# A change to a kernel

A Trainium2 kernel in raw Bass. Each change is traced through the code before it is run; then its result is given, and at the end why.

## The inputs

From the reference program:

~~~python
kernel_name = 'mk_seq_preln_d4_jaxref_r8_7c16f6'
~~~

The reference program's inputs, by name, type and shape:

~~~text
L0_attn_x: float32 [8, 512, 128]
L0_attn_W1: float32 [128, 384]
L0_attn_b1: float32 [384]
L0_attn_W2: float32 [128, 128]
L0_attn_b2: float32 [128]
L0_ffn_macro_w: float32 [128, 4]
L0_ffn_micro_w: float32 [4, 128, 2]
L0_ffn_gate_w: float32 [8, 128, 256]
L0_ffn_up_w: float32 [8, 128, 256]
L0_ffn_down_w: float32 [8, 256, 128]
L1_attn_w_qkv: float32 [128, 384]
L1_attn_b_qkv: float32 [384]
L1_attn_w_proj: float32 [128, 128]
L1_attn_b_proj: float32 [128]
L1_ffn_router_w: float32 [128, 8]
L1_ffn_w1: float32 [8, 128, 512]
L1_ffn_b1: float32 [8, 512]
L1_ffn_w2: float32 [8, 512, 128]
L1_ffn_b2: float32 [8, 128]
L2_attn_W_qkv: float32 [384, 128]
L2_attn_W_o: float32 [128, 128]
L2_ffn_w_gate: int32 [384, 128]
L2_ffn_w_up: int32 [384, 128]
L2_ffn_w_down: int32 [128, 384]
L3_attn_wq: float32 [128, 128]
L3_attn_w_down: float32 [128, 64]
L3_attn_wk_up: float32 [64, 128]
L3_attn_wv_up: float32 [64, 128]
L3_attn_wo: float32 [128, 128]
L3_ffn_gate_w: float32 [128, 8]
L3_ffn_w1: float32 [8, 128, 512]
L3_ffn_b1: float32 [8, 512]
L3_ffn_w2: float32 [8, 512, 128]
L3_ffn_b2: float32 [8, 128]
~~~

## The kernel

This version passes the check below. Parts that the changes do not touch are left out, as marked.

~~~python
from contextlib import ExitStack
import numpy as np
import concourse.bass as bass
from concourse import mybir
F32 = mybir.dt.float32
BF16 = mybir.dt.bfloat16
U16 = mybir.dt.uint16
I32 = mybir.dt.int32
U32 = mybir.dt.uint32
ALU = mybir.AluOpType
ACT = mybir.ActivationFunctionType
AX = mybir.AxisListType
B, T, D, H, HD = 8, 512, 128, 16, 8
# ... lines 14 to 19 left out
COLS = {}
def _layout():
    at = 0
    for name, n in [
# ... lines 24 to 27 left out
        ("f2_room", 174), ("cos", 512), ("sin", 512), ("l1_q", 128), ("l1_kv", 256), ("l1_bkv", 256), ("l1_bq", 1),
# ... lines 29 to 31 left out
    ]:
        COLS[name] = (at, n)
# ... lines 34 to 36 left out
NW0 = COLS["f2_room"][0]
class Seat:
    def __init__(self, eng):
        self.eng, self.known = eng, {}
    def wait_ge(self, sem, value):
        if value > self.known.get(sem.name, 0):
            self.known[sem.name] = value
            self.eng.wait_ge(sem, value)
class Steps:
    def __init__(self, sem):
        self.sem, self.now = sem, 0
# ... lines 48 to 53 left out
def lanes(pieces, gap):
    order = {}
    for engine in ("PE", "DVE", "ACT", "POOL", "SP"):
        rows = [(at[engine] + gap * b, k, name, b) for k, (name, at) in enumerate(pieces) if engine in at for b in range(B)]
# ... lines 58 to 61 left out
BLK3 = [(t, kt) for t in range(4) for kt in range(t + 1)]
STEPS0 = [
    ("l0a_s", dict(DVE=0.03, POOL=10.64)),
    ("l0a_n", dict(PE=8.18, DVE=3.8, ACT=0, POOL=26.89)),
    ("l0_q", dict(PE=13.08, ACT=5.2)),
    ("l0_kv", dict(PE=16.09, DVE=18.97)),
    ("l0_sc0", dict(PE=18.15, DVE=20.98)),
    ("l0_st", dict(PE=21.86, DVE=22.8)),
    ("l0_sc1", dict(PE=20.66, DVE=22.42)),
    ("l0_o", dict(PE=26.08, ACT=18.88)),
    ("l0_pj", dict(PE=28.12, DVE=29.57)),
    ("l0f_s", dict(DVE=29.94, POOL=40.17)),
    ("l0f_n", dict(PE=35.47, DVE=36.18, ACT=27.47)),
    ("l0t_r", dict(PE=38.01, DVE=39.18, ACT=28.61)),
    ("l0t_m", dict(DVE=40.96)),
# ... lines 77 to 83 stand in the diff
PACE0 = [x for x in ORDER0["PE"] if x[0] in ("l0a_n", "l0_q", "l0_kv", "l0_st", "l0_o", "l0_pj", "l0f_n")]
AHEAD0 = 6
FOURS, PAIRS, ONES = 3, 10, 7
PLAN3 = "4 2 1 2 2 1 2 4 1 2 2 1 2 4 1 2 1 2 2 1".split()
def plan3():
    tiles, col, wnum, seen = [], [], [], {"4": 0, "2": 0, "1": 0}
    for n, kind in enumerate(PLAN3):
        k = seen[kind]
        seen[kind] += 1
        at = {"4": [k, FOURS + k], "2": [2 * FOURS + k], "1": [2 * FOURS + PAIRS + k]}[kind]
# ... lines 94 to 107 left out
def sequences(texts):
    order = {}
    for engine, text in texts.items():
        seen, rows = {}, []
        for word in text.split():
            name, _, times = word.partition("*")
            for _ in range(int(times or 1)):
                rows.append((name, seen.get(name, 0)))
                seen[name] = seen.get(name, 0) + 1
        order[engine] = rows
    return order
ORDER1 = sequences({
    "PE": """
        g0_t*2 g0_up*2 g0_d g0_t*2 g0_d g0_up*2 g0_d g0_t g0_up g0_t*2 g0_d g0_up g0_d g0_up g0_d g0_t g0_up g0_d*2 g0_t l1a_n g0_t g0_up g0_t
        l1_kv l1_q g0_d g0_up l1_st l1a_n g0_t g0_up g0_d l1_q l1_o g0_up l1_tr l1_kv g0_d l1_pj g0_t l1_st l1a_n g0_d g0_up l1_q g0_t l1_o
        l1f_n g0_d g0_up l1_kv l1t_r g0_t l1_tr l1a_n l1t_c g0_t l1_pj g0_d g0_up l1_st l1_q l1f_n g0_d l1_o l1_kv l1_tr l1t_r g0_t g0_up
        g0_t*2 l1_pj l1t_c l1a_n l1_st g0_d l1_q g0_up l1f_n l1_o g0_d l1_kv l1_tr l1t_r g0_up l1_pj l1a_n l1t_c g0_d g0_up l1_q l1_st l1_kv
        l1_o l1f_n g0_d l1t_r l1_tr l1_pj l1a_n l1t_c l1_st l1_q l1_o l1_kv l1_tr l1f_n l1t_r l1_st l1_pj l1t_c l1a_n l1_o l1_q l1_kv l1_tr
        l1f_n l1t_r l1_pj l1t_c l1_st l1_o l1f_n l1t_r l1_tr l1_pj l1t_c l1f_n l1t_r l1t_c
    """,
    "DVE": """
        g0_up*2 g0_d*2 g0_up*2 g0_d f2_on g0_up g0_d*2 g0_up*2 l1_add l1a_s g0_d g0_up g0_d*2 g0_up l1_add l1_kv l1a_s l1_qf l1_kf g0_up l1_st
        g0_d g0_up g0_d l1_add l1_o l1a_s g0_up l1_kv l1_qf l1_kf l1_pj l1f_s g0_d*2 l1_st g0_up l1_o l1_add l1_qf l1a_s g0_d g0_up l1_kv
        l1t_r l1t_m l1_kf l1t_w l1t_e l1t_c l1_pj l1f_s g0_d l1_add g0_up l1a_s l1_st l1t_i l1_o g0_d l1_kv l1t_r l1t_m l1_qf l1_kf l1t_w
        g0_up l1_pj l1f_s l1t_e l1t_c l1t_i l1_st l1_add g0_d l1a_s g0_up l1_o g0_d l1_kv l1t_r l1t_m l1t_w l1_qf l1_kf g0_up l1_add l1_pj
        l1a_s l1t_e l1t_c l1f_s g0_up l1_st g0_d l1t_i l1_kv l1_o l1t_r l1t_m l1t_w l1_qf l1_pj l1_kf g0_d l1f_s l1t_e l1t_c l1_st l1t_i l1_o
        l1_kv l1_add l1a_s l1_qf l1_kf l1t_r l1t_m l1t_w l1_st l1_pj l1f_s l1t_e l1t_c l1t_i l1_o l1_kv l1t_r l1t_m l1_pj l1f_s l1_qf l1_kf
        l1t_w l1t_e l1t_c l1_st l1t_i l1_o l1t_r l1t_m l1_pj l1f_s l1t_w l1t_e l1t_c l1t_i l1t_r l1t_m l1t_w l1t_e l1t_c l1t_i
    """,
    "ACT": """
        g0_t*2 g0_up*2 g0_d g0_t*2 g0_d g0_up*2 g0_d g0_t*2 g0_up g0_d g0_t g0_d g0_up*2 g0_t g0_d g0_up g0_d l1a_y g0_d g0_t*2 l1a_n g0_up
        l1_q l1_qe l1_ke g0_d g0_up l1a_y g0_t*2 l1a_n g0_up g0_d l1_q g0_up l1_qe l1_tr l1a_y l1_ke g0_t l1a_n g0_d*2 g0_up l1f_y l1_q l1f_n
        g0_t l1_qe g0_d g0_up l1a_y l1_ke l1_tr g0_t l1a_n l1t_w g0_d g0_t g0_up l1f_y l1_q l1f_n g0_d l1a_y l1_tr g0_t l1_qe l1_ke g0_up g0_t
        l1t_w l1a_n g0_d l1f_y g0_up l1_q l1a_y g0_d l1f_n l1_qe l1_ke l1_tr g0_t g0_up l1t_w l1a_n g0_up g0_d l1_q l1f_y l1f_n g0_d l1_qe
        l1_tr l1_ke l1t_w l1a_y l1a_n l1_q l1f_y l1_qe l1f_n l1_tr l1_ke l1t_w l1a_y l1a_n l1_q l1f_y l1_qe l1f_n l1_ke l1_tr l1t_w l1f_y
# ... lines 143 to 150 stand in the diff
    """,
})
STEPS2 = [
    ("l2_get", dict(SP=-130)),
    ("l2_add", dict(DVE=57)),
    ("l2a_s", dict(DVE=72.71, POOL=70.88)),
    ("l2a_n", dict(PE=151.7, DVE=82.44, ACT=165.54)),
    ("l2_q", dict(PE=158.28, ACT=167.41)),
    ("l2_p1", dict(ACT=168.11, POOL=147.15)),
    ("l2_p2", dict(ACT=184.74, POOL=160.76, SP=0)),
# ... lines 161 to 165 left out
    ("l2_n1", dict(POOL=206.4)),
# ... lines 167 to 181 left out
    ("l2f_s", dict(DVE=261.78, POOL=236.28)),
    ("l2f_n", dict(PE=270.43, DVE=263.51, ACT=267.1)),
# ... lines 184 to 187 left out
    ("l3a_s", dict(DVE=272.51, POOL=263.11)),
    ("l3a_n", dict(PE=276.53, DVE=276.73, ACT=277.51)),
    ("l3_q", dict(PE=277.31, DVE=277.67, POOL=273.75)),
    ("l3_lat", dict(PE=277.39, ACT=283.14)),
    ("l3_k", dict(PE=277.81, DVE=277.75, POOL=277.33)),
    ("l3_p1", dict(ACT=291.12, POOL=279.64)),
    ("l3_p2", dict(ACT=296.47, POOL=281.42, SP=102.74)),
# ... lines 195 to 217 left out
    ("l3_n1", dict(POOL=325.32)),
# ... lines 219 to 241 left out
    ("l3_t2", dict(PE=395.97, DVE=388.65)),
    ("l3_t3", dict(PE=408.37, DVE=399.77)),
    ("l3_u", dict(PE=413.83, ACT=410.31)),
    ("l3_j", dict(PE=415.4, DVE=412.56)),
    ("l3f_s", dict(DVE=415.88, POOL=411.08)),
    ("l3f_n", dict(PE=425.92, DVE=421.17, ACT=431.55)),
    ("l3t_r", dict(PE=437.22, DVE=431.84)),
    ("l3t_m", dict(DVE=437.73)),
    ("l3t_w", dict(DVE=442.27, ACT=461.47)),
# ... lines 251 to 259 stand in the diff
         "l1a_n": 1, "l1_q": 1, "l1_kv": 1, "l1_st": 1, "l1_o": 1, "l1_tr": 1, "l1_pj": 1,
         "l2a_n": 1, "l2_q": 1, "l2_v": 1, "l2_n2": 1, "l2f_n": 1, "l2f_0": 1, "l2f_1": 1, "l2f_2": 1, "l2f_o": 1,
         "l3a_n": 1, "l3_q": 1, "l3_lat": 1, "l3_k": 1, "l3_v": 1, "l3_n2": 1}
for _t in ("l0", "l1", "l3"):
    UNITS |= {_t + "f_n": 1, _t + "t_r": 1, _t + "t_c": 1}
for _t in ("l2", "l3"):
    UNITS |= {f"{_t}_t{_i}": 1 for _i in range(4)} | {_t + "_u": 1, _t + "_j": 1}
UNITS |= {f"l2_m{_t}": 2 for _t in range(4)} | {f"l2_e{_t}": 2 for _t in range(4)}
UNITS |= {f"l3_m{_k}": 1 for _k in range(len(MAX3))} | {f"l3_e{_k}": 2 for _k in range(len(BLK3))}
FILL = (ORDER0["PE"] + ORDER1["PE"] + [("m1_up", e) for e in range(NEXP)]
        + ORDER2["PE"] + [("g3_up", s) for s in range(SLOTS[3])])
LN = ("l0a_n", "l0f_n", "l1a_n", "l1f_n", "l2a_n", "l2f_n", "l3a_n", "l3f_n")
XT_READ = {"l0a_n": ("l0_q", "l0_kv"), "l0f_n": ("l0t_r",), "l1a_n": ("l1_q", "l1_kv"), "l1f_n": ("l1t_r",), "l2a_n": ("l2_q", "l2_v"),
           "l2f_n": ("l2f_0", "l2f_1", "l2f_2"), "l3a_n": ("l3_q", "l3_lat"), "l3f_n": ("l3t_r",)}
LNSET = {"l0a_n": (0, 0), "l1a_n": (0, B), "l2a_n": (0, 2 * B), "l0f_n": (1, 0), "l1f_n": (1, B), "l2f_n": (1, 2 * B),
         "l3a_n": (2, 0), "l3f_n": (3, 0)}
TAIL0 = {"l0f_n": 0, "l1f_n": B, "l3f_n": 2 * B}
# ... lines 277 to 279 left out
def tail_no(name, b):
    return TAIL0[name] + b
def count_units():
    out, at, uses = {}, {3: 0, 4: 0}, [0] * 4
    for name, b in FILL:
        ring = 4 if name[:2] == "l0" else 3
        for k in range(UNITS.get(name, 0)):
            u = k if name == "m1_up" else at[ring] % ring
            out[name, b, k] = (u, uses[u])
            at[ring] += name != "m1_up"
            uses[u] += 1
    return out
UNIT = count_units()
SEMS = (["bar", "cst_in", "later_in", "zero0", "zero1", "zero3", "w1_in", "f2_in", "b2_in", "rows_in", "out_done",
         "pe_step", "dve_step", "act_step", "pool_step", "hb_clear",
         "bias_done", "stk0", "stk1", "max_row0", "max_row1",
         "pv0", "pv1", "og_out0", "og_out1",
         "logits_on", "hot", "tsub", "texp", "slots", "scatter0", "scatter1", "y0_in", "y1_in", "mixed",
         "tab", "pattern", "g_half", "gx0", "gx1", "gx2", "gx3", "gw0", "gw1", "gw2", "gw3", "turned", "gT", "g_act", "g_down", "g_y", "g_tok",
         "y_out0", "y_out1", "y_out2", "y_out3", "rope", "tanh", "padded", "q1_neg", "k1_neg", "q1_exp", "k1_exp", "q1_in", "q1_on", "k1_on",
         "mx0", "mx1", "m_tok", "y1_rows", "m_turn", "mT", "m_down", "m_out0", "m_out1", "m_y"]
        + [f"{n}{k}" for n in ("stats", "rstd", "xn_done") for k in range(4)]
        + [f"{n}{k}" for n in ("hi", "rest", "mid", "low", "max_hi", "max_mid", "max_low") for k in range(2)]
        + [f"x_in{b}" for b in range(8)] + [f"filled{u}" for u in range(4)] + [f"drained{u}" for u in range(4)])
def build(nc, inp, out):
    with ExitStack() as ctx:
        def sb(name, shape, dt=F32):
            return ctx.enter_context(nc.sbuf_tensor(name, shape, dt))
        PE, V, A, G, S = nc.tensor, nc.vector, nc.scalar, nc.gpsimd, nc.sync
        sem = {n: ctx.enter_context(nc.semaphore(n)) for n in SEMS}
        filled = [sem[f"filled{u}"] for u in range(4)]
        drained = [sem[f"drained{u}"] for u in range(4)]
        stk, pvd, og_out, max_row = [[sem[f"{n}{i}"] for i in range(2)] for n in ("stk", "pv", "og_out", "max_row")]
        stats, rstd_on, xn_done = [[sem[f"{n}{k}"] for k in range(4)] for n in ("stats", "rstd", "xn_done")]
        hi, rest, mid, low, max_hi, max_mid, max_low = [[sem[f"{n}{k}"] for k in range(2)]
                                                        for n in ("hi", "rest", "mid", "low", "max_hi", "max_mid", "max_low")]
        zero_sem = {k: sem[f"zero{k}"] for k in NZERO}
        gx, gw, y_out = [[sem[f"{n}{i}"] for i in range(4)] for n in ("gx", "gw", "y_out")]
        mxs, m_out, scat = [[sem[f"{n}{i}"] for i in range(2)] for n in ("mx", "m_out", "scatter")]
        X = sb("X", [128, NT, D])
        XT = sb("XT", [128, 2, 576])
        W = sb("W", [128, NW])
        Q2 = sb("Q2", [128, 8, T], BF16)
        K2 = sb("K2", [128, 8, 576], BF16)
        Q3 = [sb(f"Q3_{i}", [128, 8, T], BF16) for i in range(2)]
        K3 = [sb(f"K3_{i}", [128, 8, T], BF16) for i in range(2)]
        msp = [sb(f"msp{l}", [128, 3, 64], BF16) for l in range(2)]
        mT = [sb(f"mT{l}", [64, 3, 128], BF16) for l in range(2)]
        tco = sb("tco", [128, 4, 4, D])
        Vp = [sb(f"Vp{i}", [128, 8, H, 16]) for i in range(2)]
        MW = sb("MW", [128, 8192])
        qf = [sb(f"qf{i}", [128, T]) for i in range(2)]
# ... lines 332 to 342 left out
        hb2 = sb("hb2", [128, 3, T])
        mx = [sb(f"mx{i}", [128, 2, 8, 4]) for i in range(2)]
        rden = sb("rden", [128, 4 * H])
        cb = sb("cb", [128, 864], BF16)
        rt = sb("rt", [128, 1024])
        xr = [sb(f"xr{i}", [128, 4, 132]) for i in range(3)]
        hota = sb("hota", [128, NT, 8])
        gate = sb("gate", [128, NT])
        sidu = sb("sidu", [128, NT], U32)
        gidu = sb("gidu", [128, NT], U32)
        run = sb("run", [128, 8])
        tab = sb("tab", [128, 3, 23])
        toku = sb("toku", [128, 4, 2], U32)
# ... lines 356 to 362 stand in the diff
        def w(name):
            o, n = COLS[name]
            return W[:, o:o + n]
        ident = w("ident")
        identb = cb[:, 0:128]
        def dram(name, shape):
            return nc.dram_tensor(name, shape, F32, kind="Internal").ap()
        xs = {0: dram("xs0", (4 * 4096 + TS, 132)), 1: dram("xs1", (8192, 132)), 3: dram("xs3", (8 * 4096 + TS, 132))}
        ys = {0: dram("ys0", (4097 + 8 * 128, 128)), 1: dram("ys1", (4097 + 8 * 128, 128)), 3: out}
        IDC, NOBODY = 128, 65536.0
        zf = hb2[:, :, :].rearrange("p j t -> p (j t)")
# ... lines 374 to 385 left out
            u, n = UNIT[key[0], key[1], k]
            return u, n, ps[:, 2 * u:2 * u + 2, :].rearrange("p a n -> p (a n)")
        def after(key, k=0):
            u, n = UNIT[key[0], key[1], k]
            return n + 1
        def filled_of(key, k=0):
            return filled[UNIT[key[0], key[1], k][0]]
        def drained_of(key, k=0):
            return drained[UNIT[key[0], key[1], k][0]]
# ... lines 395 to 405 stand in the diff
        qflat = [Q3[i][:, :, :].rearrange("p s t -> p (s t)").bitcast(F32) for i in range(2)]
        kflat = [K3[i][:, :, :].rearrange("p s t -> p (s t)").bitcast(F32) for i in range(2)]
        l0_qm = [qflat[i].rearrange("p (j t) -> p j t", j=4) for i in range(2)]
        l0_kt = [kflat[i][:, 0:512] for i in range(2)]
        l0_S = [kflat[i][:, 512:1408].rearrange("p (c d) -> p c d", c=7) for i in range(2)]
        l0_oT = [tmpA[:, 1024 + 512 * i:1536 + 512 * i] for i in range(2)]
        vpad = [Vp[i][:, :, :, :].rearrange("p c h e -> p (c h e)").rearrange("p (t g j e) -> p t g j e", t=4, g=4, j=4) for i in range(2)]
        def v_dense(i, t, lo, hi):
            v = vpad[i][lo:hi, t, :, :, :]
            return bass.AP(tensor=v.tensor, offset=v.offset, ap=[list(v.ap[0]), [128, 4], [40, 4], [1, 8]])
        def l0_P(i, r, half):
            k = 4 * i + 2 * r + half
# ... lines 418 to 432 left out
        yg1 = hb2[:, 0, :].rearrange("p (t d) -> p t d", t=4)
# ... lines 434 to 436 left out
        f2o = COLS["l0_kv"][0]
        f2 = W[:, f2o:f2o + 1152]
# ... lines 439 to 461 left out
        def gviews(L):
# ... lines 463 to 468 left out
            if L == 0:
                ysb = [xp[k // 2][:, 2 * (k % 2):2 * (k % 2) + 2, :] for k in range(4)]
            else:
                ysb = [qf[k // 2][:, 256 * (k % 2):256 * (k % 2) + 256].rearrange("p (u d) -> p u d", u=2) for k in range(4)]
            return wts, hts, xst, xsT, ysb
        wts0, hts0, xst0, xsT0, ysb0 = gviews(0)
        put0 = [len(range(k, SLOTS[0], 4)) for k in range(4)]
        SLOT0 = {0: 0, 3: SLOTS[0]}
        RING0 = {L: [0 if L == 0 else len(range(k, SLOTS[0], 4)) for k in range(4)] for L in (0, 3)}
        def put3(s):
            return 32 * len(range(s % 4, SLOTS[0], 4)) + 16 * sum(TILES3[k] for k in range(s % 4, s, 4))
        def xr_clear(e, key):
# ... lines 481 to 487 stand in the diff
                e.wait_ge(filled_of(old), after(old))
        def pe_program(e):
            e = Seat(e)
            bars = 0
            def barrier():
                nonlocal bars
                bars += 1
                PE.drain().then_inc(sem["bar"], 1)
                e.wait_ge(sem["bar"], 5 * bars)
            def warm(n):
                for _ in range(n):
                    PE.matmul(ps[:, 7, :], ident, W[:, 0:512], start=True, stop=True, skip_group_check=True)
# ... lines 500 to 520 left out
            def count(L, b):
                u, n, p = unit((f"l{L}t_c", b))
                E = 4 if L == 0 else 8
                hot = hota[:, 4 * b:4 * b + 4, 0:E]
                e.wait_ge(sem["hot"], tail_no(f"l{L}f_n", b) + 1)
                e.wait_ge(drained[u], n)
                PE.matmul(p[:, 0:4 * E], w("causal"), hot, start=True, stop=True)
                PE.matmul(p[:, 512:512 + 4 * E], w("ones"), hot, start=True, stop=True).then_inc(filled[u], 1)
# ... lines 529 to 562 left out
            for name, b in ORDER0["PE"]:
# ... lines 564 to 579 left out
                elif name == "l0_st":
# ... lines 581 to 583 left out
                    for c in range(1, 8):
                        t, half = divmod(c, 2)
                        o = p[:, 128 * (c - 1):128 * c]
                        for tt in range(t):
                            m = PE.matmul(o, ktok[i][:, tt, :], v_dense(i, tt, 0, 128), start=(tt == 0), stop=(tt == t - 1 and not half))
                        if half:
                            m = PE.matmul(o, ktok[i][0:64, t, :], v_dense(i, t, 0, 64), start=(t == 0), stop=True)
                    m.then_inc(filled[u], 1)
                elif name in ("l0_sc0", "l0_sc1"):
                    r = int(name[5])
                    e.wait_ge(drained_of(("l0_q", b)), after(("l0_q", b)))
                    for half in range(2):
                        u, n, p = unit((name, b), half)
# ... lines 597 to 608 left out
                elif name == "l0_o":
                    u, n, p = unit((name, b))
                    e.wait_ge(drained_of(("l0_st", b)), after(("l0_st", b)))
                    for r in range(2):
                        for half in range(2):
                            skey = (f"l0_sc{r}", b)
                            e.wait_ge(drained_of(skey, half), after(skey, half))
# ... lines 616 to 676 left out
            for name, b in ORDER1["PE"]:
# ... lines 678 to 686 left out
                elif name == "l1_q":
# ... lines 688 to 690 left out
                    PE.matmul(p[:, 0:512], w("l1_q"), xt, start=True, stop=True).then_inc(filled[u], 1)
# ... lines 692 to 735 left out
            def m_turn(x):
                e.wait_ge(mxs[x % 2], 16 * (x // 2 + 1))
# ... lines 738 to 768 left out
            for name, b in ORDER2["PE"]:
# ... lines 770 to 787 left out
                elif name[:4] == "l2_m":
                    t = int(name[4])
                    for half in range(2):
                        u, n, p = unit((name, b), half)
# ... lines 792 to 799 left out
                        for s in range(4):
                            for r in range(4):
                                at = 128 * t + 32 * r
                                for k in range(2):
                                    m = PE.matmul(p[32 * r:32 * r + 32, 512 * k + 96 * s:512 * k + 96 * s + 96],
                                                  Q2[64 * k:64 * k + 64, 4 * half + s, at:at + 32], K2[64 * k:64 * k + 64, 4 * half + s, at:at + 96],
# ... lines 806 to 809 left out
                elif name[:4] == "l2_e":
                    t = int(name[4])
                    for half in range(2):
                        u, n, p = unit((name, b), half)
# ... lines 814 to 821 left out
                        for c in range(2):
                            at = 128 * t + 64 * c
                            for s in range(4):
                                for k in range(2):
                                    o = 512 * k + 256 * c + 64 * s
                                    m = PE.matmul(p[:, o:o + 64], K2[64 * k:64 * k + 64, 4 * half + s, at:at + 128], Q2[64 * k:64 * k + 64, 4 * half + s, at:at + 64],
                                                  start=False, stop=True, tile_position=(64 * k, 0), skip_group_check=True)
                        m.then_inc(filled[u], 1)
                elif name[:4] == "l2_o":
                    t = int(name[4])
                    ekey = (f"l2_e{t}", b)
                    for half in range(2):
                        e.wait_ge(drained_of(ekey, half), after(ekey, half))
# ... lines 835 to 843 left out
                    m.then_inc(pvd[0], 1)
# ... lines 845 to 850 left out
                elif name in ("l2f_0", "l2f_1", "l2f_2"):
                    j = int(name[4])
                    u, n, p = unit((name, b))
                    xt = xt_of("l2f_n", b)
# ... lines 855 to 857 left out
                elif name == "l2f_o":
# ... lines 859 to 862 left out
                    for t in range(4):
                        for j in range(3):
                            m = PE.matmul(p[:, 128 * t:128 * t + 128], hb2[:, j, 128 * t:128 * t + 128], f2[:, 768 + 128 * j:896 + 128 * j],
                                          start=(j == 0), stop=(j == 2))
                    m.then_inc(filled[u], 1)
                elif name == "l3_lat":
                    u, n, p = unit((name, b))
                    xt = xt_of("l3a_n", b)
# ... lines 871 to 897 left out
                elif name[:4] == "l3_e":
                    t, kt = BLK3[int(name[4])]
                    e.wait_ge(max_row[1], 96 * (b + 1))
                    for half in range(2):
                        u, n, p = unit((name, b), half)
                        e.wait_ge(drained[u], n)
                        for s in range(4):
                            for k in range(2):
                                o = 512 * k + 128 * s
                                m = PE.matmul(p[:, o:o + 128], K3[i][64 * k:64 * k + 64, 4 * half + s, 128 * kt:128 * kt + 128],
                                              Q3[i][64 * k:64 * k + 64, 4 * half + s, 128 * t:128 * t + 128], start=True, stop=True,
                                              tile_position=(64 * k, 0), skip_group_check=True)
                        m.then_inc(filled[u], 1)
                elif name[:4] == "l3_b":
                    k = int(name[4])
                    t, kt = BLK3[k]
                    ekey = (f"l3_e{k}", b)
                    for half in range(2):
                        e.wait_ge(drained_of(ekey, half), after(ekey, half))
# ... lines 917 to 924 left out
                    m.then_inc(pvd[1], 1)
# ... lines 926 to 929 left out
            e.wait_ge(og_out[1], 4 * B)
# ... lines 931 to 970 left out
        def dve_program(e):
# ... lines 972 to 981 left out
            x_at = {b: (sem[f"x_in{b}"], 16) for b in range(B)}
# ... lines 983 to 1024 left out
            def best(L, b):
                z = tl_of(L, b)
                E = 4 if L == 0 else 8
                rkey = (f"l{L}t_r", b)
                src, hot = lgs[z][:, :, 0:E], hota[:, 4 * b:4 * b + 4, 0:E]
                t0, top, r2 = rbs[z][:, 0, :, 0:E], rss[z][:, 0, :], rss[z][:, 1, :]
                e.wait_ge(drained_of(rkey), after(rkey))
                if L == 0:
                    e.wait_ge(sem["logits_on"], b + 1)
                own.end(V.tensor_reduce(out=top, in_=src, axis=AX.X, op=ALU.max))
                settled()
                own.end(V.tensor_tensor(out=t0, in0=src, in1=bc(top, 2, [128, 4, E]), op=ALU.is_equal))
# ... lines 1037 to 1041 left out
                V.tensor_tensor(out=hot, in0=t0, in1=bc(r2, 2, [128, 4, E]), op=ALU.is_equal).then_inc(sem["hot"], 1)
            def weights(L, b):
# ... lines 1044 to 1047 left out
                E = 4 if L == 0 else 8
                hot = hota[:, 4 * b:4 * b + 4, 0:E]
                sl = slice(4 * b, 4 * b + 4)
                xr_clear(e, fkey)
                if L == 0:
# ... lines 1053 to 1062 left out
                    e.wait_ge(sem["hot"], tail_no(*fkey) + 1)
                    settled()
                    own.end(V.tensor_tensor(out=d, in0=d, in1=hot, op=ALU.mult))
# ... lines 1066 to 1074 left out
                else:
                    V.tensor_tensor(out=rb[:, 1, :, :], in0=lg[:, :, 0:8], in1=bc(rs[:, 0, :], 2, [128, 4, 8]),
                                    op=ALU.subtract).then_inc(sem["tsub"], 1)
# ... lines 1078 to 1080 left out
            def gates(L, b):
# ... lines 1082 to 1085 left out
                e.wait_ge(sem["texp"], tail_no(f"l{L}f_n", b) - B + 1)
# ... lines 1087 to 1089 left out
            def counted(L, b):
                z = tl_of(L, b)
                rb = rbs[z]
                E = 4 if L == 0 else 8
# ... lines 1094 to 1107 left out
            def index(L, b):
                z = tl_of(L, b)
                rs, rb = rss[z], rbs[z]
                E = 4 if L == 0 else 8
                ckey = (f"l{L}t_c", b)
                sl = slice(4 * b, 4 * b + 4)
                hot = hota[:, sl, 0:E]
                v = rb[:, 5, :, 0:E]
                e.wait_ge(drained_of(ckey), after(ckey))
                if L == 1:
                    kp = rb[:, 6, :, :]
                    own.end(V.tensor_tensor(out=kp, in0=v, in1=bc(w("lim"), 1, [128, 4, 8]), op=ALU.is_lt))
                    settled()
                    own.end(V.tensor_tensor(out=kp, in0=kp, in1=hot, op=ALU.mult))
                    settled()
                    own.end(V.tensor_reduce(out=rs[:, 3, :], in_=kp, axis=AX.X, op=ALU.add))
                    own.end(V.tensor_tensor(out=v, in0=v, in1=kp, op=ALU.mult))
                    settled()
                    own.end(V.tensor_reduce(out=rs[:, 4, :], in_=v, axis=AX.X, op=ALU.add))
                    own.end(V.tensor_tensor(out=gate[:, sl], in0=gate[:, sl], in1=rs[:, 3, :], op=ALU.mult))
                    own.end(V.tensor_scalar(out=rs[:, 5, :], in0=rs[:, 3, :], scalar1=-1.0, scalar2=1.0, op0=ALU.mult, op1=ALU.add))
                    settled()
                    own.end(V.tensor_tensor(out=rs[:, 5, :], in0=rs[:, 5, :], in1=w("trash")[:, sl], op=ALU.mult))
                    settled()
                    own.end(V.tensor_tensor(out=rs[:, 5, :], in0=rs[:, 5, :], in1=rs[:, 4, :], op=ALU.add))
                    settled()
                    V.tensor_copy(sidu[:, sl], rs[:, 5, :]).then_inc(sem["slots"], 1)
                else:
                    own.end(V.tensor_tensor(out=v, in0=v, in1=hot, op=ALU.mult))
                    settled()
                    own.end(V.tensor_reduce(out=rs[:, 4, :], in_=v, axis=AX.X, op=ALU.add))
                    settled()
                    V.tensor_copy(sidu[:, sl], rs[:, 4, :]).then_inc(sem["slots"], 1)
            def tail(L, name, b):
# ... lines 1142 to 1155 left out
                elif name[3:] == "_i":
                    index(L, b)
# ... lines 1158 to 1160 left out
            def tables0():
                NS, NB = SLOTS[0], 4 * B
                f = lambda k, n: spare[1][:, k:k + n]
                cnt, til, new, end, val, step, ones = [f(352 + NB * k, NB) for k in range(7)]
                four = lambda a: a.rearrange("p (b e) -> p b e", b=B)
# ... lines 1166 to 1168 left out
                own.end(V.tensor_tensor(out=four(cnt), in0=runs0, in1=bc(w("run0"), 1, [128, B, 4]), op=ALU.subtract))
# ... lines 1170 to 1188 left out
                own.end(V.scalar_tensor_tensor(out=four(val), in0=bc(w("eid")[:, 0:4], 1, [128, B, 4]), scalar=4096.0, in1=four(val),
# ... lines 1190 to 1211 left out
            def tables3(level):
                E = 8
# ... lines 1214 to 1247 left out
                def limited(items, slots):
# ... lines 1249 to 1251 left out
                    own.end(V.tensor_scalar(out=left, in0=end[:, E - 1:E], scalar1=-1.0, scalar2=float(slots), op0=ALU.mult, op1=ALU.add))
                    settled()
                    own.end(V.tensor_scalar(out=end, in0=end, scalar1=float(slots), scalar2=None, op0=ALU.min))
                    own.end(V.tensor_scalar(out=sta, in0=sta, scalar1=float(slots), scalar2=None, op0=ALU.min))
                    settled()
                    own.end(V.tensor_tensor(out=take, in0=end, in1=sta, op=ALU.subtract))
                if level == 4:
                    e.wait_ge(own.sem, run_at[0])
                    e.wait_ge(sem["rope"], 2 * B)
                    for reader in ("l3_k", "l3_v"):
                        e.wait_ge(filled_of((reader, B - 1)), after((reader, B - 1)))
# ... lines 1263 to 1315 left out
            for name, b in ORDER0["DVE"]:
# ... lines 1317 to 1340 left out
                elif name in ("l0_sc0", "l0_sc1"):
# ... lines 1342 to 1344 left out
                    for half in range(2):
                        u, n, p = unit((name, b), half)
                        e.wait_ge(filled[u], n + 1)
                        V.tensor_tensor(out=l0_P(i, r, half).rearrange("p (h q) -> p h q", h=16), in0=p.rearrange("p (h q) -> p h q", h=16),
# ... lines 1349 to 1383 left out
            for name, b in ORDER1["DVE"]:
# ... lines 1385 to 1397 left out
                elif name == "l1_add":
                    e.wait_ge(sem["y0_in"], 16 * (b + 1))
                    e.wait_ge(*x_at[b])
                    V.tensor_tensor(out=X[:, 4 * b:4 * b + 4, :], in0=yg1, in1=X[:, 4 * b:4 * b + 4, :], op=ALU.add).then_inc(sem["mixed"], 1)
                    x_at[b] = (sem["mixed"], b + 1)
                elif name == "l1a_s":
# ... lines 1404 to 1408 left out
                elif name == "l1_kv":
# ... lines 1410 to 1415 left out
                    V.tensor_tensor(out=k1[i], in0=pv[:, :, 0:128], in1=bc(w("l1_bkv")[:, 0:128], 1, [128, 4, 128]), op=ALU.add)
                    V.tensor_tensor(out=l1v[i][:, :, 0:128], in0=pv[:, :, 128:256], in1=bc(w("l1_bkv")[:, 128:256], 1, [128, 4, 128]),
# ... lines 1418 to 1443 left out
                elif name == "l1_pj":
                    x_at[b] = (sem["bias_done"], B + b + 1)
# ... lines 1446 to 1449 left out
            def m_turn(x):
# ... lines 1451 to 1455 left out
                e.wait_ge(mxs[x % 2], 16 * (x // 2 + 1))
                V.tensor_tensor(out=tok1[x], in0=xst1[x % 2][:, :, IDC], in1=w("trow")[:, 4 * (x % 2):4 * (x % 2) + 4],
                                op=ALU.min).then_inc(sem["m_tok"], 1)
            def m_down(x):
                e.wait_ge(sem["b2_in"], 16)
                e.wait_ge(m_out[x % 2], 64 * (x // 2))
# ... lines 1462 to 1499 left out
            for name, b in ORDER2["DVE"]:
                if name == "l2_add":
                    e.wait_ge(sem["y1_in"], 16 * (b + 1))
                    e.wait_ge(*x_at[b])
                    for t in range(4):
                        m = V.scalar_tensor_tensor(out=X[:, 4 * b + t, :], in0=xr[0][:, t, 0:128], scalar=gate[:, 4 * b + t:4 * b + t + 1],
                                                   in1=X[:, 4 * b + t, :], op0=ALU.mult, op1=ALU.add)
                    m.then_inc(sem["mixed"], 1)
                    x_at[b] = (sem["mixed"], B + b + 1)
                elif name in ("l2a_s", "l2f_s", "l3a_s"):
                    ln_stats((name, b))
                elif name in ("l2a_n", "l2f_n", "l3a_n"):
                    ln_norm((name, b))
                elif name[:4] == "l2_m":
                    t = int(name[4])
                    e.wait_ge(max_low[0], b)
                    for half in range(2):
                        u, n, p = unit((name, b), half)
                        e.wait_ge(filled[u], n + 1)
                        V.tensor_reduce(out=mx[0][:, :, 4 * half:4 * half + 4, t],
                                        in_=p.rearrange("p (e n) -> p e n", e=2)[:, :, 0:384].rearrange("p e (s k) -> p e s k", s=4),
                                        axis=AX.X, op=ALU.max, negate=True).then_inc(drained[u], 1)
                elif name[:4] == "l3_m":
# ... lines 1523 to 1527 left out
                    V.tensor_reduce(out=mx[1][:, :, s0:s0 + ns, t],
# ... lines 1529 to 1540 left out
                elif name in ("l2f_0", "l2f_1", "l2f_2"):
# ... lines 1542 to 1544 left out
                    own.end(V.scalar_tensor_tensor(out=hb2[:, j, :], in0=hb2[:, j, :], scalar=1.0, in1=p[:, 0:512], op0=ALU.add, op1=ALU.mult))
                    settled()
                    V.tensor_tensor(out=hb2[:, j, :], in0=p[:, 512:1024], in1=hb2[:, j, :], op=ALU.mult).then_inc(drained[u], 1)
# ... lines 1548 to 1591 left out
        def act_program(e):
# ... lines 1593 to 1599 left out
            def xt_copy(key):
                name, b = key
                old = (name, b - 1) if b else ({"l1a_n": "l0a_n", "l2a_n": "l1a_n", "l1f_n": "l0f_n", "l2f_n": "l1f_n"}.get(name), B - 1)
# ... lines 1603 to 1640 left out
            for name, b in ORDER0["ACT"]:
# ... lines 1642 to 1660 left out
                elif name == "l0t_r":
                    u, n, p = unit((name, b))
                    e.wait_ge(drained[u], n + 1)
                    A.activation(lgs[b % 2][:, :, :], lgs[b % 2][:, :, :], ACT.Sigmoid).then_inc(sem["logits_on"], 1)
# ... lines 1665 to 1687 left out
            for name, b in ORDER1["ACT"]:
# ... lines 1689 to 1697 left out
                elif name in ("l1a_y", "l1f_y"):
                    ln_norm((name[:3] + "_n", b))
                elif name == "l1_q":
# ... lines 1701 to 1705 left out
                elif name in ("l1_qe", "l1_ke"):
                    j = 0 if name == "l1_qe" else 1
                    src = q1[i] if j == 0 else k1[i].rearrange("p t d -> p (t d)")
                    made = ("l1_q" if j == 0 else "l1_kv", b)
                    e.wait_ge(drained_of(made), after(made))
                    e.wait_ge(sem["q1_on" if j == 0 else "k1_on"], b)
                    A.activation(rr[j][:, :], src, ACT.Relu, scale=-1.0).then_inc(sem["q1_neg" if j == 0 else "k1_neg"], 1)
# ... lines 1713 to 1720 left out
                elif name == "l1t_w":
                    d = rbs[b % 2][:, 1, :, :]
                    e.wait_ge(sem["tsub"], b + 1)
                    A.activation(d, d, ACT.Exp).then_inc(sem["texp"], 1)
# ... lines 1725 to 1736 left out
            for name, b in ORDER2["ACT"]:
# ... lines 1738 to 1754 left out
                elif name == "l2_v":
                    u, n, p = unit((name, b))
                    if b:
                        e.wait_ge(pvd[0], 4 * b)
# ... lines 1759 to 1762 left out
                elif name == "l3_v":
                    u, n, p = unit((name, b))
                    if b > 1:
                        e.wait_ge(pvd[1], len(BLK3) * (b - 1))
# ... lines 1767 to 1770 left out
                elif name[:4] == "l2_e":
                    t = int(name[4])
                    if t > 1 or b:
                        e.wait_ge(pvd[0], 4 * b + t - 1)
                    for half in range(2):
                        u, n, p = unit((name, b), half)
                        e.wait_ge(filled[u], n + 1)
                        A.activation(P2[t % 2][:, 1024 * half:1024 * half + 1024], p, ACT.Exp).then_inc(drained[u], 1)
                elif name[:4] == "l3_e":
                    k = int(name[4])
                    if (k, b) == (0, B - 1):
# ... lines 1782 to 1785 left out
                    if k > 1 or b:
                        e.wait_ge(pvd[1], len(BLK3) * b + k - 1)
                    for half in range(2):
                        u, n, p = unit((name, b), half)
                        e.wait_ge(filled[u], n + 1)
                        A.activation(P3[k % 2][:, 1024 * half:1024 * half + 1024], p, ACT.Exp).then_inc(drained[u], 1)
                elif name[:4] == "l2_o":
# ... lines 1793 to 1796 left out
                    e.wait_ge(pvd[0], 4 * b + t + 1)
                    A.copy(opb[0][t % 2].rearrange("p g q -> p (g q)"), ps[:, 6, :]).then_inc(og_out[0], 1)
                elif name[:4] == "l3_b" and BLK3[int(name[4])][0] == BLK3[int(name[4])][1]:
                    t = BLK3[int(name[4])][0]
# ... lines 1801 to 1803 left out
                    e.wait_ge(pvd[1], len(BLK3) * b + int(name[4]) + 1)
# ... lines 1805 to 1813 left out
                elif name in ("l2f_0", "l2f_1", "l2f_2"):
# ... lines 1815 to 1821 left out
                    A.activation(hb2[:, j, :], p[:, 0:512], ACT.Tanh, scale=0.5).then_inc(sem["tanh"], 1)
# ... lines 1823 to 1829 left out
                elif name == "l3t_w":
                    d = rbs[0][:, 1, :, :]
                    e.wait_ge(sem["tsub"], B + b + 1)
                    A.activation(d, d, ACT.Exp).then_inc(sem["texp"], 1)
# ... lines 1834 to 1852 left out
        def pool_program(e):
# ... lines 1854 to 1892 left out
            def split_max(key, l):
                b = key[1]
                no = b
                mv = mx[l][:, :, :, :].rearrange("p e s t -> p (e s t)")
                if b:
                    old = (key[0][:4] + "2", b - 1)
                    e.wait_ge(filled_of(old), after(old))
                for half in range(2):
                    last = ("l2_m3", b) if l == 0 else (f"l3_m{len(MAX3) - 2 + half}", b)
                    e.wait_ge(drained_of(last, half if l == 0 else 0), after(last, half if l == 0 else 0))
                G.tensor_copy(msp[l][:, 0, :], mv).then_inc(max_hi[l], 1)
                e.wait_ge(max_hi[l], 2 * no + 1)
                G.tensor_tensor(out=mv, in0=mv, in1=msp[l][:, 0, :], op=ALU.subtract).then_inc(max_hi[l], 1)
                e.wait_ge(max_hi[l], 2 * no + 2)
# ... lines 1907 to 1919 stand in the diff
            own.end(G.memset(npow[:, :], -0.5))
            e.wait_ge(own.sem, own.now)
            G.memset(zf[:, 0:1056].rearrange("p (r d) -> p r d", r=8)[:, :, IDC:IDC + 1], NOBODY).then_inc(sem["pattern"], 1)
            G.memset(Vp[0][:, :, :, :], 0.0)
            rstd(("l0a_s", 0))
            barrier()
            for name, b in ORDER0["POOL"]:
                if name in ("l0a_s", "l0f_s"):
                    if (name, b) != ("l0a_s", 0):
# ... lines 1929 to 1936 stand in the diff
            def put(s, k, dst, y, how, tiles=2):
                e.wait_ge(sem["g_tok"], s + 1)
                for v in range(tiles):
                    at = bass.IndirectOffsetOnAxis(ap=toku[:, k, v:v + 1], axis=0)
                    G.indirect_dma_start(out=dst, out_offset=at, in_=y[:, v, :], in_offset=None, compute_op=how).then_inc(y_out[k], 16)
            for name, b in ORDER1["POOL"]:
                if name in ("l1a_s", "l1f_s"):
                    rstd((name, b))
                elif name == "g0_p":
# ... lines 1946 to 1953 stand in the diff
            for x in range(NEXP):
                e.wait_ge(sem["m_tok"], x + 1)
                for v in range(4):
                    e.wait_ge(sem["m_y"], 2 * x + v // 2 + 1)
                    G.indirect_dma_start(out=ys[1], out_offset=bass.IndirectOffsetOnAxis(ap=tok1[x][:, v:v + 1], axis=0),
                                         in_=ysb1[x % 2][:, v, :], in_offset=None).then_inc(m_out[x % 2], 16)
            for k in range(2):
                e.wait_ge(m_out[k], 64 * (NEXP // 2))
            barrier()
            for name, b in ORDER2["POOL"]:
                if name in ("l2a_s", "l2f_s", "l3a_s", "l3f_s"):
                    rstd((name, b))
                elif name in ("l2_n1", "l3_n1"):
                    split_max((name, b), int(name[1]) - 2)
                elif name == "l2_p1":
                    split1((name, b), 0, drained_of(("l2_q", b)), after(("l2_q", b)))
                elif name == "l3_p1":
                    split1((name, b), 1, sem["rope"], 2 * b + 2)
                elif name in ("l2_p2", "l3_p2"):
                    split2((name, b), int(name[1]) - 2)
                elif name in ("l3_q", "l3_k"):
# ... lines 1975 to 1982 stand in the diff
            ysb3 = gviews(3)[4]
            e.wait_ge(sem["out_done"], 16 * (B + 3))
            for s in range(SLOTS[3]):
                put(SLOT0[3] + s, s % 4, out, ysb3[s % 4], ALU.add, TILES3[s])
            for s in range(SLOTS[3], SLOTS[3] + 4):
                e.wait_ge(y_out[s % 4], put3(s))
        def sp_program(e):
            e = Seat(e)
            bars = 0
            def barrier():
                nonlocal bars
# ... lines 1994 to 2014 left out
            def fetch_w(L, s):
                k, E = s % 4, 4 if L == 0 else 8
                src = inp["l0_moe"] if L == 0 else inp["l3_moe"]
                S.dma_start(gviews(L)[0][k], src[bass.ds(slot_row(1, s if L == 0 else COL3[WNUM3.index(s)], 128 * E - 128), 128), :]).then_inc(gw[k], 16)
# ... lines 2019 to 2023 left out
            def grouped_ahead(L):
                if L == 0:
                    for b in (B - 2, B - 1):
                        e.wait_ge(filled_of(("l0_o", b)), after(("l0_o", b)))
                else:
                    e.wait_ge(pvd[0], 4 * B)
                    e.wait_ge(pvd[1], len(BLK3) * B)
                e.wait_ge(sem["tab"], 1 if L == 0 else 2)
                fetch_w(L, 0)
            def fetch(L, s):
# ... lines 2034 to 2038 left out
                for n in W_NEXT[L].get(s, []):
                    fetch_w(L, n)
            S.dma_start(X[:, 0:4, :], inp["x"][:, 0:4, :]).then_inc(sem["x_in0"], 16)
            S.dma_start(W[:, 0:NW0], inp["pack"][:, 0:NW0]).then_inc(sem["cst_in"], 16)
            for b in range(1, B):
                S.dma_start(X[:, 4 * b:4 * b + 4, :], inp["x"][:, 4 * b:4 * b + 4, :]).then_inc(sem[f"x_in{b}"], 16)
            S.dma_start(W[:, NW0:NW], inp["pack"][:, NW0:NW]).then_inc(sem["later_in"], 16)
# ... lines 2046 to 2049 left out
            for name, b in ORDER0["SP"]:
                if name == "zero":
# ... lines 2052 to 2054 left out
                    k, dst, src = zeros[b]
                    S.dma_start(dst, src).then_inc(zero_sem[k], 16)
# ... lines 2057 to 2068 left out
            for name, b in ORDER1["SP"]:
# ... lines 2070 to 2073 left out
                elif name == "l1_get":
# ... lines 2075 to 2077 left out
                    e.wait_ge(sem["mixed"], b)
                    S.dma_start(yg1, ys[0][1 + T * b:1 + T * b + T, :].rearrange("(t p) d -> p t d", p=128)).then_inc(sem["y0_in"], 16)
# ... lines 2080 to 2084 left out
            def m_fetch(x):
# ... lines 2086 to 2088 left out
                S.dma_start(xst1[x % 2], xs[1][512 * x:512 * x + 512, :].rearrange("(u p) d -> p u d", p=128)).then_inc(mxs[x % 2], 16)
# ... lines 2090 to 2099 left out
            for name, b in ORDER2["SP"]:
                if name == "l2_get":
                    e.wait_ge(sem["mixed"], B + b)
                    S.dma_start(xr[0][:, :, 0:128], ys[1][1 + T * b:1 + T * b + T, :].rearrange("(t p) d -> p t d", p=128)).then_inc(sem["y1_in"], 16)
# ... lines 2104 to 2107 left out
                elif name == "l3_p2":
                    if b > 1:
                        last = (f"l3_e{len(BLK3) - 1}", b - 2)
                        e.wait_ge(filled_of(last, 1), after(last, 1))
                    stack(("l3_p1", b), 1)
                elif name in ("l2_n2", "l3_n2"):
# ... lines 2114 to 2121 left out
                    for o in range(3):
                        for k in range(1 if l == 1 and b == B - 1 else 2):
# ... lines 2124 to 2194 left out
def kernel(**inputs):
# ... lines 2196 to 2211 left out
    c["l1_q"], c["l1_kv"] = wq[:, 0:128], wq[:, 128:384]
    c["l1_bkv"] = _spread(z["L1_attn_b_qkv"][128:384])
# ... lines 2214 to 2225 left out
    arrays = {
        "pack": np.concatenate([np.asarray(c[n]).reshape(128, -1) for n in COLS], 1),
# ... lines 2228 to 2251 left out
    return np.ascontiguousarray(r.results[0]["out_dram"][1:1 + B * T]).reshape(B, T, D)
~~~

## The check

Each version is built for the chip and then run in the instruction-level simulator with its race detector on. The run must end, and the outputs must be finite and agree with the reference within bounds. A version can fail by a data race, a semaphore race, a deadlock, NaN or inf, wrong values, a read of memory that it has not written, or a refusal by the build. The simulator fills memory that was never written with NaN and refuses most reads of bytes that still belong to an earlier tile.

## Change 1, to the kernel above

~~~diff
--- before.py
+++ after.py
@@ -77,7 +77,8 @@
     ("l0t_w", dict(DVE=43.9)),
     ("l0t_c", dict(PE=41.89, DVE=43.97)),
     ("l0t_i", dict(DVE=44.35)),
-    ("l0t_x", dict(POOL=54.98)),
+    ("l0t_x", dict(POOL=55.3)),
+    ("l0t_y", dict(POOL=57.1)),
 ]
 ORDER0 = lanes(STEPS0, 7.53)
 ORDER0["SP"] = [("zero", k) for k in range(sum(NZERO.values()))]
@@ -143,8 +144,8 @@
         l1f_n l1_tr l1t_w l1f_y l1f_n l1t_w
     """,
     "POOL": """
-        g0_p*5 l1a_s g0_p*3 l1a_s g0_p l1a_y*2 l1a_s g0_p*2 l1f_s g0_p l1a_s g0_p l1f_s l1a_s l1a_y g0_p*2 l1t_x l1f_s l1a_y*2 l1a_s g0_p*2
-        l1t_x l1f_s l1a_s l1a_y l1t_x g0_p*2 l1f_s l1t_x l1a_s l1f_s l1a_y*2 l1t_x l1f_s l1t_x l1f_s l1t_x*2
+        g0_p*5 l1a_s g0_p*3 l1a_s g0_p l1a_y*2 l1a_s g0_p*2 l1f_s g0_p l1a_s g0_p l1f_s l1a_s l1a_y g0_p*2 l1f_s l1t_x l1a_y*2 l1t_y l1a_s g0_p*2
+        l1f_s l1t_x l1a_s l1a_y l1t_y l1t_x g0_p*2 l1f_s l1t_y l1a_s l1t_x l1f_s l1a_y*2 l1t_y l1t_x l1f_s l1t_y l1t_x l1f_s l1t_y l1t_x l1t_y l1t_x l1t_y
     """,
     "SP": """
         g0_f*4 f2 g0_f*4 l1_get g0_f*4 l1_get*2 g0_f*4 l1_get*2 g0_f*3 l1_get*2 w1*7 l1_get w1*9
@@ -251,9 +252,13 @@
     ("l3t_e", dict(DVE=443)),
     ("l3t_c", dict(PE=454.94, DVE=445.71)),
     ("l3t_i", dict(DVE=446.06)),
-    ("l3t_x", dict(POOL=480.36)),
+    ("l3t_x", dict(POOL=485.7)),
+    ("l3t_y", dict(POOL=486.7)),
 ]
 ORDER2 = lanes(STEPS2, 74.5)
+for half in ("l3t_x", "l3t_y"):
+    ORDER2["POOL"].remove((half, B - 2))
+    ORDER2["POOL"].insert(ORDER2["POOL"].index(("l3f_s", B - 1)), (half, B - 2))
 NEXP = 8
 UNITS = {"l0a_n": 1, "l0_q": 1, "l0_kv": 1, "l0_st": 1, "l0_sc0": 2, "l0_sc1": 2, "l0_o": 1, "l0_pj": 1,
          "g0_up": 2, "g3_up": 2, "m1_up": 2,
@@ -356,7 +361,8 @@
         row_at = sb("row_at", [128, 2, 23], I32)
         npow = sb("npow", [128, 4])
         mark = sb("mark", [128, 2])
-        xp = [sb(f"xp{i}", [128, 4, 128]) for i in range(2)]
+        xpb = sb("xp", [128, 1024])
+        xp = [xpb[:, 512 * i:512 * i + 512].rearrange("p (t d) -> p t d", t=4) for i in range(2)]
         spm = [sb(f"spm{i}", [128, 3, T], BF16) for i in range(2)]
         tl0 = sb("tl0", [128, 296])
         ps = ctx.enter_context(nc.psum_tensor("ps", [128, 8, 512], F32))
@@ -395,11 +401,15 @@
         XTS = [XT[:, 0, :], XT[:, 1, :]]
         spls = [spl, spm]
         qks = [(qf[0][:, :], kf[:, :]), (rr[0][:, :], rr[1][:, :])]
+        third = lambda a: a[:, 0:528].rearrange("p (t n) -> p t n", t=4)
+        rows_of = {"l0f_n": [xr[0], xr[1], third(xpb[:, :])],
+                   "l1f_n": [xr[0], xr[1], third(hb2[:, 1:3, :].rearrange("p j t -> p (j t)"))],
+                   "l3f_n": [xr[1], third(W[:, COLS["l1_q"][0]:COLS["l1_bkv"][0] + 256])]}
         def xr_of(key):
             name, b = key
-            if name in ("l0f_n", "l1f_n"):
-                return xr[b % 2]
-            return {"l2f_n": xp[0], "l3a_n": xp[1], "l3f_n": xr[1]}.get(name, xr[2])
+            if name in rows_of:
+                return rows_of[name][b % len(rows_of[name])]
+            return {"l2f_n": xp[0], "l3a_n": xp[1]}.get(name, xr[2])
         def xt_cols(key):
             k = LNSET[key[0]][0]
             return XTS[k][:, 32:544] if k < 2 else (tc4, oT4)[k - 2][:, :, :].rearrange("p t d -> p (t d)")
@@ -481,7 +491,7 @@
             name, b = key
             old = (name, b - 1) if b else ({"l1a_n": "l0a_n", "l2a_n": "l1a_n"}.get(name), B - 1)
             if name in ("l0f_n", "l1f_n", "l3f_n"):
-                n = tail_no(name, b) - (1 if name == "l3f_n" else 2)
+                n = tail_no(name, b) - len(rows_of[name])
                 if n >= 0:
                     e.wait_ge(scat[n % 2], 64 * (n // 2 + 1))
             elif old[0]:
@@ -1907,13 +1917,13 @@
                 G.tensor_copy(msp[l][:, 1, :], mv).then_inc(max_mid[l], 1)
                 e.wait_ge(max_mid[l], no + 1)
                 G.tensor_tensor(out=msp[l][:, 2, :], in0=mv, in1=msp[l][:, 1, :], op=ALU.subtract).then_inc(max_low[l], 1)
-            def scatter(L, b):
+            def scatter(L, b, half):
                 key = (f"l{L}f_n", b)
                 src = xr_of(key)
                 n = tail_no(*key)
                 e.wait_ge(sem["slots"], n + 1)
                 e.wait_ge(zero_sem[L], 16 * NZERO[L])
-                for t in range(4):
+                for t in (2 * half, 2 * half + 1):
                     G.indirect_dma_start(out=xs[L], out_offset=bass.IndirectOffsetOnAxis(ap=sidu[:, 4 * b + t:4 * b + t + 1], axis=0),
                                          in_=src[:, t, :], in_offset=None).then_inc(scat[n % 2], 16)
             own.end(G.memset(zf, 0.0))
@@ -1929,8 +1939,8 @@
                         rstd((name, b))
                 elif name == "l0a_n":
                     add_bias(("l0a_n", b), "l0_b2")
-                elif name == "l0t_x":
-                    scatter(0, b)
+                elif name in ("l0t_x", "l0t_y"):
+                    scatter(0, b, 0 if name == "l0t_x" else 1)
             for k in range(2):
                 e.wait_ge(scat[k], 32 * B)
             barrier()
@@ -1946,8 +1956,8 @@
                     put(b, b % 4, ys[0], ysb0[b % 4], ALU.bypass)
                 elif name == "l1a_y":
                     add_bias(("l1a_n", b), "l1_bproj")
-                elif name == "l1t_x":
-                    scatter(1, b)
+                elif name in ("l1t_x", "l1t_y"):
+                    scatter(1, b, 0 if name == "l1t_x" else 1)
             for k in range(2):
                 e.wait_ge(scat[k], 64 * B)
             barrier()
@@ -1975,8 +1985,10 @@
                     dst = qks[1][0 if name == "l3_q" else 1]
                     e.wait_ge(drained_of((name, b)), after((name, b)))
                     G.tensor_tensor(out=dst, in0=dst, in1=rope_t, op=ALU.add).then_inc(sem["rope"], 1)
-                elif name == "l3t_x":
-                    scatter(3, b)
+                elif name in ("l3t_x", "l3t_y"):
+                    if b == B - 2:
+                        e.wait_ge(pvd[1], len(BLK3) * B)
+                    scatter(3, b, 0 if name == "l3t_x" else 1)
             for k in range(2):
                 e.wait_ge(scat[k], 96 * B)
             barrier()
~~~

### Trace

1. The hunks in order.
 - STEPS0: `l0t_x` moves to POOL=55.3, and `l0t_y` is added at 57.1.
 - ORDER1 POOL: each `l1t_x` is joined by an `l1t_y`, and some `l1f_s` move ahead.
 - STEPS2: `l3t_x` is at 485.7 and `l3t_y` at 486.7. Both halves for b=6 are moved before `l3f_s` 7.
 - `xp` becomes two views of `xpb` [128,1024].
 - `rows_of`: three row buffers for l0f_n and l1f_n (the third in `xpb`, or in `hb2[:,1:3]`), and two for l3f_n (the second in W at `l1_q`).
 - `xr_clear`: the waited tail is `tail_no - len(rows_of[name])`, still on `scat[n % 2]`.
 - `scatter` takes `half` and issues two DMAs per call. The three POOL loops are adapted, with a `pvd[1]` wait for b=6 in layer 3.

2. Counts. Each half issues 2 DMAs of 16, so a tail adds 64 to `scat[n % 2]`. After layer 0, four tails per parity give 256 = 32*8. After layer 1 the value is 512 = 64*8, and after layer 3 it is 768 = 96*8. ORDER1 POOL holds eight `l1t_x` and eight `l1t_y`, each y after its x. The final waits agree.

3. Shapes. `third` takes 528 columns as [4,132]. `xpb` has 1024 and hb2 rows 1 to 2 have 1024. In W, l1_q, l1_kv and l1_bkv are adjacent, 128+256+256 = 640 columns. `xp[i]` still covers 512 columns as [4,128]. SBUF does not grow. All views are SBUF sources of an indirect DMA from gpsimd, which is legal.

4. Lifetimes of the borrowed bytes. `yg1` is hb2 row 0, disjoint from rows 1 to 2. `xpb` serves as ysb for layer 0's grouped stage, whose puts stand in ORDER1, after the barrier that follows the layer 0 scatters. In layer 3 the W columns hold layer 1 weights, whose last readers `l1_q`, `l1_kv` and the two `l1_bkv` adds stand in ORDER1. The zero DMAs read `zf` in hb2; the lines that order their end before later hb2 writers are left out. The printed lines show no collision here.

5. Layer 3 keeps distance 2: tail m waits for m-2. The b=6 halves stand before `l3f_s` 7, and their `pvd[1]` wait is for 288-style work, `len(BLK3)*B` = 80. Those increments come from PE `l3_b` blocks of b=7, which precede batch 7's f-norm. The blocks need splits and the max of b=7, with POOL times near 325+, or earlier than `l3f_s` 7 at 411.08 plus the gap. No cycle is seen.

6. Does `xr_clear` still identify one scatter with its semaphore? Before, tail m waited for m-2. Scatter m has the same parity but is issued only after the row buffer of m is written, hence after that wait, so no other increment could fill it. Now tail m waits for m-3, on `scat[(m-3) % 2]`. Scatter m-1 has the same parity, and its increments go to the same semaphore. It may be issued before the wait of m unless some edge prevents it. `scatter` itself waits only for `slots` >= n+1 and `zero_sem`.

7. Layer 0, m=3. The wait is `scat[0] >= 64`, while scatter 2 also adds to `scat[0]`. On DVE, `l0f_n` for b=3 sits at 36.18+22.59 = 58.77 and `l0t_i` for b=2 at 44.35+15.06 = 59.41. If the norm on DVE calls `xr_clear` (its lines are left out), DVE meets the wait before it raises `slots` for tail 2, so scatter 2 cannot be issued first. The gap is constant, so this holds for m=3 to 7. POOL reaches `l0t_y` 0 at 57.1, after `l0f_s` 2 (55.23) and before `l0f_s` 3 (62.76), with no visible cycle. Layer 0 closes on that order.

8. Layer 1, tails 8 to 15. Tails 8, 9 and 10 wait for 5, 6 and 7, all completed before the barrier. Tail 11 (b=3) waits `scat[0] >= 64*(8//2+1)` = 320. The base is 256, scatter 8 (b=0) adds 64, and scatter 10 (b=2) adds 64 to the same semaphore. Here the norm runs on ACT: `l1f_y` calls `ln_norm`. DVE calls `xr_clear` in `weights`, at `l1t_w`.

9. Can scatter 10 be issued before tail 11's waits are met by scatter 8 alone? DVE runs `l1a_s l1t_e l1t_c l1f_s g0_up l1_st g0_d l1t_i l1_kv l1_o l1t_r l1t_m l1t_w`. By count this is `l1t_e` 2, `l1f_s` 3, `l1t_i` 2, then `l1t_w` 3. So `slots` for tail 10 is raised before DVE's own wait for tail 11.

10. Does `l1t_i` 2 depend on ACT's `l1f_y` 3? ACT has `l1t_w` 2, `l1a_n`, `g0_up`, `g0_d`, `l1_q`, then `l1f_y` 3, so `texp` for b=2 comes before it. On PE, the `g0_d` that DVE consumes before `l1t_i` 2 is the one before the last. The last one follows `l1f_n` 3, and DVE takes it after `l1t_w` 3. `l1_st` 4 on PE also precedes `l1f_n` 3. Nothing printed forces `l1f_y` 3 ahead of `l1t_i` 2.

11. Does POOL order it? New order: `l1f_s` 2, `l1t_x` 0, `l1a_y*2`, `l1t_y` 0, ..., `l1f_s` 3, `l1t_x` 1, `l1a_s`, `l1a_y`, `l1t_y` 1, `l1t_x` 2. The `l1a_y` before it is number 5, whose ACT norm stands between `l1f_y` 2 and `l1f_y` 3. POOL issues scatter 10 with no wait on `scat[0]`. The earlier tail 10 waits concern tail 7 on `scat[1]`. So no wait on `scat[0]` orders the completion of scatter 8 before the issue of scatter 10.

12. Consequence: unless another edge orders the two, `scat[0] >= 320` can be met by some increments of scatter 8 plus some of scatter 10. The Trainium skill's DMA page warns of exactly this: two DMAs in flight on one semaphore let the later one's early completions fill the count, and issue on one queue gives no completion order. After a wait so met, ACT could overwrite `xr[0]` while scatter 8 still reads it. The data hazard follows from the same wait, but the ambiguous wait is met first.

13. Weighing: counts, shapes and borrowed bytes hold on the printed lines, and layer 0 is shielded by the DVE order. Layer 1's three-deep ring over two semaphores leaves the wait for tail 11 open to increments from two scatters, unless another edge orders them. The forecast is a semaphore race reported on `scat0`. The remaining doubt is an unseen edge in the left-out lines.

Verdict before the run: it fails with a semaphore race (chance of passing: 23 in 100).

### Result

The version failed with a semaphore race.

~~~text
SemaphoreRace: Pool (I-19724) increments semaphore 130:scatter0 from 384 to 400 and is not ordered after Activation (I-17809)'s wait for it >= 384, which can be met by Pool (I-19685) (incremented it to 368), Pool (I-19688) (incremented it to 384) and also by Pool (I-19688) (incremented it to 384) and this update: on hardware the wait may pass after either.
~~~

## Trying a fix

Step 6 found the fault. Here Activation waits for tail 13: n = 10 gives `scatter0` >= 64*(10//2+1) = 384. Pool's 368 and 384 end scatter 10; 384 to 400 is scatter 12. Scatter n must be ordered after scatter n-2 has completed.

~~~diff
--- before.py
+++ after.py
@@ -1922,4 +1922,6 @@
                 src = xr_of(key)
                 n = tail_no(*key)
+                if n > 1:
+                    e.wait_ge(scat[n % 2], 64 * (n // 2))
                 e.wait_ge(sem["slots"], n + 1)
                 e.wait_ge(zero_sem[L], 16 * NZERO[L])
~~~

Pool now waits for 384 before scatter 12, so its increments follow all those that Activation's wait counts; the same holds for each n in every layer. The new wait counts only DMAs that Pool issued earlier, so it adds no cycle, and all final counts, buffers and halves stay. The doubt is a hidden fault in a borrowed buffer, above all the layer 3 rows in `W`, which the first run may not have reached. Chance of passing: 80 in 100.

The patched version passed the check.

The run confirms the added Pool wait in the simulator; the patched version was not run on a chip. It cures the fault but adds more order than needed: "must be ordered" is too strong, since a semaphore per row buffer in `xr_clear` and `scatter` would also do. It gives up issuing scatter n while scatter n-2 is in flight. Three buffers and the halves stay. In layer 3, with two buffers, the new wait repeats order already there.

## Why change 1 failed

The rule comes from the Trainium skill's DMA page: DMAs in flight together on one semaphore can fill a count before the first has landed, so a wait must be met only by the increments it is meant for. Before the change, layers 0 and 1 had distance two: the next tail of the waited parity was m itself, issued after its own wait. On a chip the norm could otherwise overwrite rows that an earlier scatter still reads.

The trace in hindsight. Step 6 decided it: distance three over two parities, with no edge from the norm's wait to the same-parity scatter.

Step 13 says "leaves the wait for tail 11 open". The reported wait is tail 13's, and its buffer is the `hb2` view rather than `xr[0]`. Tail 11's wait came earlier and was not reported, so it was not left open.

Step 5's "288-style work" is false: the wait value is 10*8 = 80. Its "Layer 3 keeps distance 2" is false too: the old `xr_clear` subtracted 1 for `l3f_n`, so the change raises that distance from one to two. Step 6's "Before, tail m waited for m-2" and "Now tail m waits for m-3" hold for layers 0 and 1 only.

Steps 4, 5 and 7 rested partly on left-out lines. The patched version keeps the borrowed buffers, the moved b=6 halves and the `pvd[1]` wait, so those doubts close for the simulator.

To carry over. When a buffer ring driven by DMA is made deeper, check that its completion semaphores rotate with the same depth, or that each transfer is issued only after the previous one on its semaphore has completed or after the waits for the earlier count have passed. Otherwise a later transfer in flight can fill the count meant for the earlier one.
